# A change to a kernel

A Trainium2 kernel in Tile for eight cores. Each change is traced through the code before it is run; then its result is given, and at the end why.

## The inputs

From the reference program:

~~~python
kernel_name = 'mk_macaron_d1_jaxref_r4_000b4e'
~~~

The reference program's inputs, by name, type and shape, before any split over the cores:

~~~text
L0_attn_x: bfloat16 [4, 1024, 512]
L0_attn_wq: bfloat16 [512, 512]
L0_attn_wk: bfloat16 [512, 512]
L0_attn_wv: bfloat16 [512, 512]
L0_attn_wo: bfloat16 [512, 512]
L0_attn_inv_freq: bfloat16 [16]
L0_ffn_W1: bfloat16 [2048, 512]
L0_ffn_W2: bfloat16 [512, 2048]
L0_ffn_W3: bfloat16 [2048, 512]
~~~

## The kernel

This version passes the check below.

~~~python
import numpy as np
import concourse.bass as bass
from concourse import mybir
F32 = mybir.dt.float32
BF = mybir.dt.bfloat16
ALU = mybir.AluOpType
ACT = mybir.ActivationFunctionType
AX = mybir.AxisListType
ALL = (("core_a", "core_b", "hbm"))
GROUPS = [list(range(8))]
EPS = 1e-5
def input_shard_spec():
    r = (ALL, None)
    return {
        "L0_attn_x": (("core_a", "core_b"), "hbm", None),
        "L0_ffn_W1": r,
        "L0_ffn_W2": r,
        "L0_ffn_W3": r,
        "L0_attn_wq": r,
        "L0_attn_wk": r,
        "L0_attn_wv": r,
        "L0_attn_wo": r,
    }
def _had(n):
    h = np.array([[1.0]], dtype=np.float32)
    while h.shape[0] < n:
        h = np.block([[h, h], [h, -h]])
    return h
def kernel(tc, ins, outs):
    import ml_dtypes
    nc = tc.nc
    x, out = ins["L0_attn_x"], outs[0]
    W1, W2, W3 = ins["L0_ffn_W1"], ins["L0_ffn_W2"], ins["L0_ffn_W3"]
    wq, wk, wv, wo = (ins["L0_attn_" + n] for n in ("wq", "wk", "wv", "wo"))
    cn = np.concatenate([np.eye(128), _had(128) / 64], axis=1)
    consts_d = nc.inline_tensor(cn.astype(ml_dtypes.bfloat16), name="consts_c")
    r = np.arange(32)
    mask_np = np.where((r[:, None] // 2 % 2) == (r[None, :] // 2 % 2), 0.0, -1e30).astype(np.float32)
    mask_d = nc.inline_tensor(np.tile(mask_np, (4, 1)), name="mask_c")
    from contextlib import ExitStack
    es = ExitStack()
    with es:
        cst = es.enter_context(tc.tile_pool(name="cst", bufs=1))
        wrk = es.enter_context(tc.tile_pool(name="wrk", bufs=2))
        ps = es.enter_context(tc.tile_pool(name="ps", bufs=2, space=bass.MemoryType.PSUM))
        consts = cst.tile([128, 256], BF, name="consts")
        ident, had = consts[:, 0:128], consts[:, 128:256]
        mask = cst.tile([128, 32], F32, name="mask")
        w1s = cst.tile([128, 2, 512], BF, name="w1s")
        w3s = cst.tile([128, 2, 512], BF, name="w3s")
        w2s = cst.tile([64, 2048], BF, name="w2s")
        qks = cst.tile([128, 512], BF, name="qks")
        vos = cst.tile([128, 512], BF, name="vos")
        xall = cst.tile([128, 4, 512], BF, name="xall")
        xs = [xall[:, t, :] for t in range(4)]
        nhalf = cst.tile([128, 4], F32, name="nhalf")
        nc.vector.memset(nhalf[:], -0.5)
        warm = cst.tile([128, 4], F32, name="warm")
        nc.scalar.activation(warm[:], nhalf[:], ACT.Silu)
        w1v = W1[:, :].rearrange("(b p) k -> b p k", p=128)
        w3v = W3[:, :].rearrange("(b p) k -> b p k", p=128)
        xv = x[:, :, :].rearrange("a (t p) d -> (a t) p d", p=128)
        with tc.high_priority():
            nc.sync.dma_start(w1s[:, 0, :], w1v[0])
            nc.scalar.dma_start(consts[:], consts_d[:])
            nc.sync.dma_start(xall[:, 0, :], xv[0])
            nc.sync.dma_start(xall[:, 1, :], xv[1])
            nc.sync.dma_start(w3s[:, 0, :], w3v[0])
            nc.sync.dma_start(xall[:, 2, :], xv[2])
            nc.sync.dma_start(xall[:, 3, :], xv[3])
            nc.sync.dma_start(w1s[:, 1, :], w1v[1])
            nc.sync.dma_start(w3s[:, 1, :], w3v[1])
        mw1 = [cst.tile([128, 4, 128], BF, name=f"mw1{b}") for b in range(2)]
        mw3 = [cst.tile([128, 4, 128], BF, name=f"mw3{b}") for b in range(2)]
        aw1 = [cst.tile([128, 8, 4, 128], BF, name=f"aw1{b}") for b in range(2)]
        aw3 = [cst.tile([128, 8, 4, 128], BF, name=f"aw3{b}") for b in range(2)]
        mine2 = cst.tile([128, 16, 64], BF, name="mine2")
        allw2 = cst.tile([128, 8, 16, 64], BF, name="allw2")
        mina = [cst.tile([128, 4, 128], BF, name=f"mina{w}") for w in range(2)]
        alla = [cst.tile([128, 8, 4, 128], BF, name=f"alla{w}") for w in range(2)]
        vop = cst.tile([128, 512], BF, name="vop")
        def copy(eng, dst, src):
            return (nc.scalar.copy if eng == "a" else nc.vector.tensor_copy)(dst, src)
        def tr4(dst, src, eng, tag="tr", psv=None):
            p = ps.tile([128, 4, 128], BF, tag=tag)
            for c in range(4):
                nc.tensor.transpose(p[:, c, :], src[:, c * 128:(c + 1) * 128], ident)
            return copy(eng, dst, psv(p[:]) if psv else p[:])
        def norm(xins, tag):
            n = len(xins)
            st = wrk.tile([128, n, 6], F32, tag="st")
            mv = wrk.tile([128, n, 2], F32, tag="mv")
            rs = wrk.tile([128, n], F32, tag="rs")
            for i, xin in enumerate(xins):
                nc.vector.bn_stats(st[:, i, :], xin)
                nc.vector.bn_aggr(mv[:, i, :], st[:, i, :])
            nc.vector.tensor_scalar(mv[:, :, 1], mv[:, :, 1], EPS, None, ALU.add)
            nc.gpsimd.tensor_tensor(rs[:], mv[:, :, 1], nhalf[:, 0:n], ALU.pow)
            res = []
            for i, xin in enumerate(xins):
                xh = wrk.tile([128, 512], BF, tag=tag)
                nc.vector.tensor_scalar(xh[:], xin, mv[:, i, 0:1], rs[:, i:i + 1], ALU.subtract, ALU.mult)
                res.append(xh)
            return res
        C = float(np.sqrt(0.5))
        xT = [cst.tile([128, 4, 256], BF, name=f"xT{g}") for g in range(2)]
        hT = [cst.tile([128, 16, 256], BF, name=f"hT{g}") for g in range(2)]
        x1 = [cst.tile([128, 512], F32, name=f"x1{t}") for t in range(4)]
        x2 = [cst.tile([128, 512], F32, name=f"x2{t}") for t in range(4)]
        def gate(hdst, gp, up):
            sg = wrk.tile([128, 512], F32, tag="sg")
            nc.scalar.activation(sg[:], gp, ACT.Silu)
            nc.vector.scalar_tensor_tensor(hdst, up, C, sg[:], ALU.mult, ALU.mult)
        def down(h, tsl, acc, cols=slice(0, 8)):
            for i in range(16):
                g = 2 * (i % 8) + i // 8
                nc.tensor.matmul(acc, h[:, i, tsl], allw2[:, cols, g, :], start=(i == 0), stop=(i == 15))
        st = [dict() for _ in range(4)]
        def att_n(t):
            st[t]["a"] = wrk.tile([128, 4, 128], BF, tag="aT", name="aT")
            (xh,) = norm([x1[t][:]], "xh")
            tr4(st[t]["a"][:], xh, "a")
        def att_qkv(t):
            aT = st[t]["a"]
            gt = []
            for w in range(3):
                acc = ps.tile([128, 512], F32, tag="acc")
                for k in range(4):
                    c0 = (w % 2) * 64
                    nc.tensor.matmul(acc[:], aT[:, k, :], alla[w // 2][:, :, k, c0:c0 + 64], start=(k == 0), stop=(k == 3))
                nat = wrk.tile([128, 512], BF, tag="nat")
                nc.scalar.copy(nat[:], acc[:])
                G = wrk.tile([128, 16, 8, 2], F32, tag=f"G{w}")
                nc.vector.transpose(G[:].rearrange("q p h e -> q h p e"), nat[:].bitcast(F32))
                gt.append(G[:].rearrange("q p h e -> q (p h e)").bitcast(BF).rearrange("q (p r) -> q p r", r=32))
            st[t]["q"], st[t]["k"], vG = gt
            vP = wrk.tile([128, 16, 32], BF, tag="vP")
            nc.vector.transpose(vP[:], vG.rearrange("q p r -> q (p r)"))
            st[t]["v"] = vP
        def att_s(t):
            qG, kG = st[t]["q"], st[t]["k"]
            S = ps.tile([128, 16, 32], F32, tag="tr")
            for j in range(4):
                sl = slice(32 * j, 32 * j + 32)
                for p in range(16):
                    nc.tensor.matmul(S[sl, p, :], qG[sl, p, :],
                                     kG[sl, p, :], start=True, stop=True,
                                     tile_position=(32 * j, 32 * j))
            bc = [128, 16, 32]
            Sm = wrk.tile(bc, F32, tag="Sm")
            nc.vector.tensor_tensor(Sm[:], S[:], mask[:].unsqueeze(1).broadcast_to(bc), ALU.add)
            mx = wrk.tile([128, 16], F32, tag="mx")
            nc.vector.tensor_reduce(mx[:], Sm[:], AX.X, ALU.max)
            nc.vector.tensor_tensor(Sm[:], Sm[:], mx[:].unsqueeze(2).broadcast_to(bc), ALU.subtract)
            A = wrk.tile(bc, BF, tag="A")
            nc.scalar.activation(A[:], Sm[:], ACT.Exp, scale=float(1.0 / np.sqrt(32.0)))
            sm = wrk.tile([128, 16], F32, tag="sm")
            nc.vector.tensor_reduce(sm[:], A[:], AX.X, ALU.add)
            rc = wrk.tile([128, 16], F32, tag="rc")
            nc.vector.reciprocal(rc[:], sm[:])
            An = wrk.tile(bc, BF, tag="An")
            nc.vector.tensor_tensor(An[:], A[:], rc[:].unsqueeze(2).broadcast_to(bc), ALU.mult)
            AT = wrk.tile(bc, BF, tag="AT")
            nc.vector.transpose(AT[:], An[:])
            st[t]["A"] = AT
        def att_v(t):
            vP, AT = st[t]["v"], st[t]["A"]
            OT = ps.tile([128, 16, 32], F32, tag="tr")
            for j in range(4):
                sl = slice(32 * j, 32 * j + 32)
                for p in range(16):
                    nc.tensor.matmul(OT[sl, p, :], vP[sl, p, :], AT[sl, p, :], start=True, stop=True,
                                     tile_position=(32 * j, 32 * j))
            OG = wrk.tile([128, 8, 16, 4], BF, tag="OG")
            nc.scalar.copy(OG[:].rearrange("q h p e -> q p h e"), OT[:].rearrange("q p (h e) -> q p h e", e=4))
            On = wrk.tile([128, 512], BF, tag="On")
            nc.vector.transpose(On[:].bitcast(F32), OG[:].rearrange("q h p e -> q (h p e)").bitcast(F32))
            st[t]["O"] = On
        def att_ot(t):
            st[t]["oT"] = wrk.tile([128, 4, 128], BF, tag="oT", name="oT")
            tr4(st[t]["oT"][:], st[t]["O"], "a")
        def att_o(t):
            oT = st[t]["oT"]
            acc = ps.tile([128, 512], F32, tag="acc")
            for k in range(4):
                nc.tensor.matmul(acc[:], oT[:, k, :], alla[1][:, :, k, 64:128], start=(k == 0), stop=(k == 3))
            nc.vector.tensor_tensor(x2[t][:], acc[:], x1[t][:], ALU.add)
        def f2_norm(t):
            fT = wrk.tile([128, 4, 128], BF, tag="fT")
            (xh,) = norm([x2[t][:]], "xh")
            tr4(fT[:], xh, "a")
            st[t]["f"] = fT
            st[t]["h"] = wrk.tile([128, 16, 128], BF, tag="h2", name="h2")
        def ups(aw, p, src, n, q):
            nb = 512 // n
            for c in range(nb):
                i = q * nb + c
                for k in range(4):
                    nc.tensor.matmul(p[:, c, :], aw[i // 8][:, i % 8, k, :], src[:, k, :], start=(k == 0), stop=(k == 3))
        def up_tiles(n):
            return (ps.tile([128, 512 // n, n], F32, tag="g", name="gp"), ps.tile([128, 512 // n, n], F32, tag="u", name="up"))
        def flat2(a):
            return a.rearrange("p c n -> p (c n)")
        def f2_up(t, q):
            fT, h2 = st[t]["f"], st[t]["h"]
            gp, up = up_tiles(128)
            ups(aw1, gp, fT, 128, q)
            ups(aw3, up, fT, 128, q)
            gate(flat2(h2[:, q * 4:q * 4 + 4, :]), flat2(gp[:]), flat2(up[:]))
        ov = out[:, :, :].flatten_outer_dims().rearrange("(r t p) d -> t p r d", r=8, p=128)
        def send(dst, y, w):
            yg = wrk.tile([128, 8, w], BF, tag=f"yg{w}", name="yg")
            with tc.collective(replica_groups=GROUPS, shared_outs=[yg[:]], sems=1) as cc:
                cc.remote_dma_broadcast_einops(yg[:], y, remote_sem=cc.sems[0], repeat="R p f -> S p R f")
                cc.wait_inc(cc.sems[0], 16, acquire=[yg[:]])
            nc.sync.dma_start(dst, yg[:])
        def f2_down(t, c=0, n=8):
            sl, w = slice(c * 64, (c + n) * 64), n * 64
            acc = ps.tile([128, w], F32, tag="acc", name="acc")
            down(st[t]["h"], slice(0, 128), acc[:], slice(c, c + n))
            y = cst.tile([128, w], BF, name=f"y{t}{c}")
            nc.vector.tensor_tensor(y[:], acc[:], x2[t][:, sl], ALU.add)
            send(ov[t][:, :, sl], y[:], w)
        def f1_down(t):
            acc = ps.tile([128, 512], F32, tag="acc")
            down(hT[t // 2], slice(t % 2 * 128, t % 2 * 128 + 128), acc[:])
            nc.vector.tensor_tensor(x1[t][:], acc[:], xs[t], ALU.add)
        def f1_up(g, q):
            gp, up = up_tiles(256)
            ups(aw1, gp, xT[g], 256, q)
            ups(aw3, up, xT[g], 256, q)
            gate(flat2(hT[g][:, q * 2:q * 2 + 2, :]), flat2(gp[:]), flat2(up[:]))
        def flat(a, r):
            n = len(a.shape) - (2 if r else 1)
            names = " ".join("abc"[:n])
            pre = "p r " if r else "p "
            return a[:].rearrange(f"{pre}{names} -> {pre}({names})")
        pairs = [(aw1[0], mw1[0]), (aw3[0], mw3[0]), (aw1[1], mw1[1]), (aw3[1], mw3[1]), (alla[0], mina[0]), (allw2, mine2), (alla[1], mina[1])]
        with tc.manual_schedule(engines={mybir.EngineType.PE}):
            with tc.collective(replica_groups=GROUPS, shared_outs=[d[:] for d, _ in pairs], sems=len(pairs)) as cc:
                def bcast(i):
                    d, m = pairs[i]
                    cc.remote_dma_broadcast_einops(flat(d, True), flat(m, False), remote_sem=cc.sems[i], repeat="R p f -> S p R f")
                def landed(i):
                    cc.wait_inc(cc.sems[i], 16, acquire=[pairs[i][0][:]])
                def x_norm(g):
                    for t, xh in zip((2 * g, 2 * g + 1), norm([xs[2 * g], xs[2 * g + 1]], "xh")):
                        last = tr4(xT[g][:, :, t % 2 * 128:t % 2 * 128 + 128], xh, "va"[t % 2], "acc")
                    return last
                tr4(mw1[0][:], w1s[:, 0, :], "a")
                bcast(0)
                mw3c = tr4(mw3[0][:], w3s[:, 0, :], "a")
                bcast(1)
                last = x_norm(0)
                late = [nc.sync.dma_start(w2s[:], W2[:, :]),
                        nc.sync.dma_start(qks[0:64, :], wq[:, :]), nc.sync.dma_start(qks[64:128, :], wk[:, :]),
                        nc.sync.dma_start(vop[0:64, :], wv[:, :]), nc.sync.dma_start(vos[64:128, :], wo[:, :]),
                        nc.sync.dma_start(mask[:], mask_d[:])]
                tc.add_manual_dep(late[0].ins, mw3c.ins.name,
                                  mybir.DependencyInfo(mybir.DependencyClass.Sync, mybir.DependencyReason.DATA))
                for d0, d1 in zip(late, late[1:]):
                    tc.add_manual_dep(d1.ins, d0.ins.name,
                                      mybir.DependencyInfo(mybir.DependencyClass.NoSync, mybir.DependencyReason.DATA))
                tr4(mw1[1][:], w1s[:, 1, :], "a")
                bcast(2)
                tr4(mw3[1][:], w3s[:, 1, :], "v")
                bcast(3)
                landed(0)
                gu = [up_tiles(256) for _ in range(2)]
                for q in range(2):
                    ups(aw1, gu[q][0], xT[0], 256, q)
                x_norm(1)
                landed(1)
                w2p = ps.tile([128, 16, 64], BF, tag="tr")
                for b in range(16):
                    nc.tensor.transpose(w2p[:, b, :], w2s[:, b * 128:(b + 1) * 128], ident[0:64, 0:64])
                w2t = cst.tile([128, 16, 64], BF, name="w2t")
                nc.scalar.copy(w2t[:], w2p[:])
                gp, up = gu[0]
                ups(aw3, up, xT[0], 256, 0)
                gate(flat2(hT[0][:, 0:2, :]), flat2(gp[:]), flat2(up[:]))
                h0 = ps.tile([128, 512], F32, tag="acc")
                h1 = ps.tile([128, 512], F32, tag="acc")
                nc.tensor.matmul(h0[:], had, w2t[:, 0:8, :].rearrange("p b d -> p (b d)"), start=True, stop=True)
                nc.tensor.matmul(h1[:], had, w2t[:, 8:16, :].rearrange("p b d -> p (b d)"), start=True, stop=True)
                hA = wrk.tile([128, 16, 64], F32, tag="yg512")
                hB = wrk.tile([128, 16, 64], F32, tag="yg512")
                h0s = cst.tile([128, 512], F32, name="h0s")
                nc.scalar.copy(h0s[:], h0[:])
                nc.vector.tensor_tensor(hA[:, 0:8, :].rearrange("p b d -> p (b d)"), h0s[:], h1[:], ALU.add)
                nc.vector.tensor_tensor(hA[:, 8:16, :].rearrange("p b d -> p (b d)"), h0s[:], h1[:], ALU.subtract)
                src, dst = hA, hB
                for s in (4, 2, 1):
                    if s == 1:
                        dst = mine2
                    sv = src[:].rearrange("p (g two s) d -> p g two (s d)", two=2, s=s)
                    dv = dst[:].rearrange("p (g two s) d -> p g two (s d)", two=2, s=s)
                    nc.vector.tensor_tensor(dv[:, :, 0], sv[:, :, 0], sv[:, :, 1], ALU.add)
                    nc.gpsimd.tensor_tensor(dv[:, :, 1], sv[:, :, 0], sv[:, :, 1], ALU.subtract)
                    src, dst = dst, src
                gp, up = gu[1]
                ups(aw3, up, xT[0], 256, 1)
                gate(flat2(hT[0][:, 2:4, :]), flat2(gp[:]), flat2(up[:]))
                f1_up(0, 2)
                pair4 = "p k (w h d) -> p k w d h"
                tr4(mina[0][:].rearrange("p k (w d h) -> p k w d h", w=2, h=2), qks, "a",
                    psv=lambda p: p.rearrange(pair4, w=2, h=2))
                bcast(4)
                bcast(5)
                f1_up(0, 3)
                nc.gpsimd.tensor_copy(vop[64:128, :].rearrange("c (p d h) -> c p d h", d=32, h=2),
                                      vos[64:128, :].rearrange("c (p h d) -> c p d h", d=32, h=2))
                pv = ps.tile([128, 4, 128], BF, tag="tr", name="pv")
                for k in range(4):
                    nc.tensor.transpose(pv[:, k, :], vop[:, k * 128:k * 128 + 128], ident)
                nc.scalar.copy(mina[1][:, :, 0:64].rearrange("p k (d h) -> p k d h", h=2),
                               pv[:, :, 0:64].rearrange("p k (h d) -> p k d h", h=2))
                nc.vector.tensor_copy(mina[1][:, :, 64:128], pv[:, :, 64:128])
                bcast(6)
                landed(2)
                landed(3)
                for q in range(4, 8):
                    f1_up(0, q)
                f1_up(1, 0); f1_up(1, 1)
                landed(4)
                landed(5)
                landed(6)
        f1_down(0); f1_down(1)
        att_n(0); att_qkv(0); att_s(0); att_n(1); att_qkv(1); att_s(1)
        att_v(0); att_ot(0); att_o(0); att_v(1); att_ot(1); att_o(1)
        for q in range(2, 8):
            f1_up(1, q)
        f1_down(2); f1_down(3)
        f2_norm(0); f2_norm(1)
        att_n(2); att_qkv(2); att_s(2); att_n(3); att_qkv(3); att_s(3)
        att_v(2); att_ot(2); att_o(2); att_v(3); att_ot(3); att_o(3)
        for t in (0, 1):
            for q in range(4):
                f2_up(t, q)
            f2_down(t)
        f2_norm(2); f2_norm(3)
        with tc.manual_schedule(engines={mybir.EngineType.PE}):
            for q in range(4):
                f2_up(2, q)
            f2_up(3, 0)
            f2_down(2, 0, 4)
            f2_up(3, 1); f2_up(3, 2)
            f2_down(2, 4, 2)
            f2_up(3, 3)
            f2_down(2, 6, 2)
            f2_down(3, 0, 4); f2_down(3, 4, 2); f2_down(3, 6, 2)
~~~

## The check

Each version is built for the chip and then run in the instruction-level simulator with its race detector on. The run must end, and the outputs must be finite and agree with the reference within bounds. A version can fail by a data race, a semaphore race, a deadlock, NaN or inf, wrong values, a read of memory that it has not written, or a refusal by the build. The simulator fills memory that was never written with NaN and refuses most reads of bytes that still belong to an earlier tile. Tile gives a tile its slot at its first write; tiles of one tag take their slots in the order in which the code first writes them, while other ready work may be reordered; a deadlock over slots is found when the kernel is built.

## Change 1, to the kernel above

~~~diff
--- before.py
+++ after.py
@@ -53,6 +53,8 @@
         vos = cst.tile([128, 512], BF, name="vos")
         xall = cst.tile([128, 4, 512], BF, name="xall")
         xs = [xall[:, t, :] for t in range(4)]
+        zero = cst.tile([128, 512], BF, name="zero")
+        nc.vector.memset(zero[:], 0.0)
         nhalf = cst.tile([128, 4], F32, name="nhalf")
         nc.vector.memset(nhalf[:], -0.5)
         warm = cst.tile([128, 4], F32, name="warm")
@@ -66,8 +68,7 @@
             nc.sync.dma_start(xall[:, 0, :], xv[0])
             nc.sync.dma_start(xall[:, 1, :], xv[1])
             nc.sync.dma_start(w3s[:, 0, :], w3v[0])
-            nc.sync.dma_start(xall[:, 2, :], xv[2])
-            nc.sync.dma_start(xall[:, 3, :], xv[3])
+            nc.sync.dma_start(w2s[:], W2[:, :])
             nc.sync.dma_start(w1s[:, 1, :], w1v[1])
             nc.sync.dma_start(w3s[:, 1, :], w3v[1])
         mw1 = [cst.tile([128, 4, 128], BF, name=f"mw1{b}") for b in range(2)]
@@ -208,19 +209,20 @@
             ups(aw3, up, fT, 128, q)
             gate(flat2(h2[:, q * 4:q * 4 + 4, :]), flat2(gp[:]), flat2(up[:]))
         ov = out[:, :, :].flatten_outer_dims().rearrange("(r t p) d -> t p r d", r=8, p=128)
-        def send(dst, y, w):
-            yg = wrk.tile([128, 8, w], BF, tag=f"yg{w}", name="yg")
-            with tc.collective(replica_groups=GROUPS, shared_outs=[yg[:]], sems=1) as cc:
-                cc.remote_dma_broadcast_einops(yg[:], y, remote_sem=cc.sems[0], repeat="R p f -> S p R f")
-                cc.wait_inc(cc.sems[0], 16, acquire=[yg[:]])
-            nc.sync.dma_start(dst, yg[:])
-        def f2_down(t, c=0, n=8):
-            sl, w = slice(c * 64, (c + n) * 64), n * 64
-            acc = ps.tile([128, w], F32, tag="acc", name="acc")
-            down(st[t]["h"], slice(0, 128), acc[:], slice(c, c + n))
-            y = cst.tile([128, w], BF, name=f"y{t}{c}")
-            nc.vector.tensor_tensor(y[:], acc[:], x2[t][:, sl], ALU.add)
-            send(ov[t][:, :, sl], y[:], w)
+        pieces = [(0, 0, 8), (1, 0, 8), (2, 0, 8), (3, 0, 4), (3, 4, 4)]
+        ybuf = [cst.tile([128, n * 64], BF, name=f"y{t}{c}") for t, c, n in pieces]
+        yall = [cst.tile([128, 8, n * 64], BF, name=f"yg{t}{c}") for t, c, n in pieces]
+        def f2_down(j, blocks=None):
+            t, c, n = pieces[j]
+            b0, nb = blocks or (0, n)
+            acc = ps.tile([128, nb * 64], F32, tag="acc", name="acc")
+            down(st[t]["h"], slice(0, 128), acc[:], slice(c + b0, c + b0 + nb))
+            nc.vector.tensor_tensor(ybuf[j][:, b0 * 64:(b0 + nb) * 64], acc[:],
+                                    x2[t][:, (c + b0) * 64:(c + b0 + nb) * 64], ALU.add)
+        def f2_store(j):
+            t, c, n = pieces[j]
+            landed(first_piece + j)
+            nc.sync.dma_start(ov[t][:, :, c * 64:(c + n) * 64], yall[j][:])
         def f1_down(t):
             acc = ps.tile([128, 512], F32, tag="acc")
             down(hT[t // 2], slice(t % 2 * 128, t % 2 * 128 + 128), acc[:])
@@ -235,100 +237,105 @@
             names = " ".join("abc"[:n])
             pre = "p r " if r else "p "
             return a[:].rearrange(f"{pre}{names} -> {pre}({names})")
-        pairs = [(aw1[0], mw1[0]), (aw3[0], mw3[0]), (aw1[1], mw1[1]), (aw3[1], mw3[1]), (alla[0], mina[0]), (allw2, mine2), (alla[1], mina[1])]
+        pairs = [(aw1[0], mw1[0]), (aw3[0], mw3[0]), (aw1[1], mw1[1]), (aw3[1], mw3[1]), (allw2, mine2), (alla[0], mina[0]), (alla[1], mina[1])]
+        pairs += list(zip(yall, ybuf))
+        first_piece = len(pairs) - len(pieces)
+        cc = es.enter_context(tc.collective(replica_groups=GROUPS, shared_outs=[d[:] for d, _ in pairs], sems=len(pairs)))
+        def bcast(i):
+            d, m = pairs[i]
+            cc.remote_dma_broadcast_einops(flat(d, True), flat(m, False), remote_sem=cc.sems[i], repeat="R p f -> S p R f")
+        def landed(i):
+            cc.wait_inc(cc.sems[i], 16, acquire=[pairs[i][0][:]])
+        def x_norm(g):
+            for t, xh in zip((2 * g, 2 * g + 1), norm([xs[2 * g], xs[2 * g + 1]], "xh")):
+                tr4(xT[g][:, :, t % 2 * 128:t % 2 * 128 + 128], xh, "va"[t % 2], "acc")
+        def warm_up(n):
+            w = ps.tile([128, 512], F32, tag="u", name="w")
+            for _ in range(n):
+                nc.tensor.matmul(w[:], zero[:, 0:128], zero[:], start=True, stop=True)
+        DATA = mybir.DependencyReason.DATA
         with tc.manual_schedule(engines={mybir.EngineType.PE}):
-            with tc.collective(replica_groups=GROUPS, shared_outs=[d[:] for d, _ in pairs], sems=len(pairs)) as cc:
-                def bcast(i):
-                    d, m = pairs[i]
-                    cc.remote_dma_broadcast_einops(flat(d, True), flat(m, False), remote_sem=cc.sems[i], repeat="R p f -> S p R f")
-                def landed(i):
-                    cc.wait_inc(cc.sems[i], 16, acquire=[pairs[i][0][:]])
-                def x_norm(g):
-                    for t, xh in zip((2 * g, 2 * g + 1), norm([xs[2 * g], xs[2 * g + 1]], "xh")):
-                        last = tr4(xT[g][:, :, t % 2 * 128:t % 2 * 128 + 128], xh, "va"[t % 2], "acc")
-                    return last
-                tr4(mw1[0][:], w1s[:, 0, :], "a")
-                bcast(0)
-                mw3c = tr4(mw3[0][:], w3s[:, 0, :], "a")
-                bcast(1)
-                last = x_norm(0)
-                late = [nc.sync.dma_start(w2s[:], W2[:, :]),
-                        nc.sync.dma_start(qks[0:64, :], wq[:, :]), nc.sync.dma_start(qks[64:128, :], wk[:, :]),
-                        nc.sync.dma_start(vop[0:64, :], wv[:, :]), nc.sync.dma_start(vos[64:128, :], wo[:, :]),
-                        nc.sync.dma_start(mask[:], mask_d[:])]
-                tc.add_manual_dep(late[0].ins, mw3c.ins.name,
-                                  mybir.DependencyInfo(mybir.DependencyClass.Sync, mybir.DependencyReason.DATA))
-                for d0, d1 in zip(late, late[1:]):
-                    tc.add_manual_dep(d1.ins, d0.ins.name,
-                                      mybir.DependencyInfo(mybir.DependencyClass.NoSync, mybir.DependencyReason.DATA))
-                tr4(mw1[1][:], w1s[:, 1, :], "a")
-                bcast(2)
-                tr4(mw3[1][:], w3s[:, 1, :], "v")
-                bcast(3)
-                landed(0)
-                gu = [up_tiles(256) for _ in range(2)]
-                for q in range(2):
-                    ups(aw1, gu[q][0], xT[0], 256, q)
-                x_norm(1)
-                landed(1)
-                w2p = ps.tile([128, 16, 64], BF, tag="tr")
-                for b in range(16):
-                    nc.tensor.transpose(w2p[:, b, :], w2s[:, b * 128:(b + 1) * 128], ident[0:64, 0:64])
-                w2t = cst.tile([128, 16, 64], BF, name="w2t")
-                nc.scalar.copy(w2t[:], w2p[:])
-                gp, up = gu[0]
-                ups(aw3, up, xT[0], 256, 0)
-                gate(flat2(hT[0][:, 0:2, :]), flat2(gp[:]), flat2(up[:]))
-                h0 = ps.tile([128, 512], F32, tag="acc")
-                h1 = ps.tile([128, 512], F32, tag="acc")
-                nc.tensor.matmul(h0[:], had, w2t[:, 0:8, :].rearrange("p b d -> p (b d)"), start=True, stop=True)
-                nc.tensor.matmul(h1[:], had, w2t[:, 8:16, :].rearrange("p b d -> p (b d)"), start=True, stop=True)
-                hA = wrk.tile([128, 16, 64], F32, tag="yg512")
-                hB = wrk.tile([128, 16, 64], F32, tag="yg512")
-                h0s = cst.tile([128, 512], F32, name="h0s")
-                nc.scalar.copy(h0s[:], h0[:])
-                nc.vector.tensor_tensor(hA[:, 0:8, :].rearrange("p b d -> p (b d)"), h0s[:], h1[:], ALU.add)
-                nc.vector.tensor_tensor(hA[:, 8:16, :].rearrange("p b d -> p (b d)"), h0s[:], h1[:], ALU.subtract)
-                src, dst = hA, hB
-                for s in (4, 2, 1):
-                    if s == 1:
-                        dst = mine2
-                    sv = src[:].rearrange("p (g two s) d -> p g two (s d)", two=2, s=s)
-                    dv = dst[:].rearrange("p (g two s) d -> p g two (s d)", two=2, s=s)
-                    nc.vector.tensor_tensor(dv[:, :, 0], sv[:, :, 0], sv[:, :, 1], ALU.add)
-                    nc.gpsimd.tensor_tensor(dv[:, :, 1], sv[:, :, 0], sv[:, :, 1], ALU.subtract)
-                    src, dst = dst, src
-                gp, up = gu[1]
-                ups(aw3, up, xT[0], 256, 1)
-                gate(flat2(hT[0][:, 2:4, :]), flat2(gp[:]), flat2(up[:]))
-                f1_up(0, 2)
-                pair4 = "p k (w h d) -> p k w d h"
-                tr4(mina[0][:].rearrange("p k (w d h) -> p k w d h", w=2, h=2), qks, "a",
-                    psv=lambda p: p.rearrange(pair4, w=2, h=2))
-                bcast(4)
-                bcast(5)
-                f1_up(0, 3)
-                nc.gpsimd.tensor_copy(vop[64:128, :].rearrange("c (p d h) -> c p d h", d=32, h=2),
-                                      vos[64:128, :].rearrange("c (p h d) -> c p d h", d=32, h=2))
-                pv = ps.tile([128, 4, 128], BF, tag="tr", name="pv")
-                for k in range(4):
-                    nc.tensor.transpose(pv[:, k, :], vop[:, k * 128:k * 128 + 128], ident)
-                nc.scalar.copy(mina[1][:, :, 0:64].rearrange("p k (d h) -> p k d h", h=2),
-                               pv[:, :, 0:64].rearrange("p k (h d) -> p k d h", h=2))
-                nc.vector.tensor_copy(mina[1][:, :, 64:128], pv[:, :, 64:128])
-                bcast(6)
-                landed(2)
-                landed(3)
-                for q in range(4, 8):
-                    f1_up(0, q)
-                f1_up(1, 0); f1_up(1, 1)
-                landed(4)
-                landed(5)
-                landed(6)
+            warm_up(5)
+            tr4(mw1[0][:], w1s[:, 0, :], "a")
+            bcast(0)
+            warm_up(1)
+            mw3c = tr4(mw3[0][:], w3s[:, 0, :], "a")
+            bcast(1)
+            late = [nc.sync.dma_start(xall[:, 2, :], xv[2]), nc.sync.dma_start(xall[:, 3, :], xv[3]),
+                    nc.sync.dma_start(qks[0:64, :], wq[:, :]), nc.sync.dma_start(qks[64:128, :], wk[:, :]),
+                    nc.sync.dma_start(vop[0:64, :], wv[:, :]), nc.sync.dma_start(vos[64:128, :], wo[:, :]),
+                    nc.sync.dma_start(mask[:], mask_d[:])]
+            tc.add_manual_dep(late[0].ins, mw3c.ins.name, mybir.DependencyInfo(mybir.DependencyClass.Sync, DATA))
+            for d0, d1 in zip(late, late[1:]):
+                tc.add_manual_dep(d1.ins, d0.ins.name, mybir.DependencyInfo(mybir.DependencyClass.NoSync, DATA))
+            warm_up(1)
+            tr4(mw1[1][:], w1s[:, 1, :], "a")
+            bcast(2)
+            tr4(mw3[1][:], w3s[:, 1, :], "v")
+            bcast(3)
+            w2p = ps.tile([128, 16, 64], BF, tag="tr")
+            for b in range(16):
+                nc.tensor.transpose(w2p[:, b, :], w2s[:, b * 128:(b + 1) * 128], ident[0:64, 0:64])
+            x_norm(0)
+            w2t = cst.tile([128, 16, 64], BF, name="w2t")
+            nc.scalar.copy(w2t[:], w2p[:])
+            landed(0)
+            gu = [up_tiles(256) for _ in range(2)]
+            for q in range(2):
+                ups(aw1, gu[q][0], xT[0], 256, q)
+            landed(1)
+            h0 = ps.tile([128, 512], F32, tag="acc")
+            h1 = ps.tile([128, 512], F32, tag="acc")
+            nc.tensor.matmul(h0[:], had, w2t[:, 0:8, :].rearrange("p b d -> p (b d)"), start=True, stop=True)
+            nc.tensor.matmul(h1[:], had, w2t[:, 8:16, :].rearrange("p b d -> p (b d)"), start=True, stop=True)
+            hA = wrk.tile([128, 16, 64], F32, tag="h2")
+            hB = wrk.tile([128, 16, 64], F32, tag="h2")
+            h0s = cst.tile([128, 512], F32, name="h0s")
+            nc.scalar.copy(h0s[:], h0[:])
+            nc.vector.tensor_tensor(hA[:, 0:8, :].rearrange("p b d -> p (b d)"), h0s[:], h1[:], ALU.add)
+            nc.vector.tensor_tensor(hA[:, 8:16, :].rearrange("p b d -> p (b d)"), h0s[:], h1[:], ALU.subtract)
+            src, dst = hA, hB
+            for s in (4, 2, 1):
+                if s == 1:
+                    dst = mine2
+                sv = src[:].rearrange("p (g two s) d -> p g two (s d)", two=2, s=s)
+                dv = dst[:].rearrange("p (g two s) d -> p g two (s d)", two=2, s=s)
+                nc.vector.tensor_tensor(dv[:, :, 0], sv[:, :, 0], sv[:, :, 1], ALU.add)
+                nc.gpsimd.tensor_tensor(dv[:, :, 1], sv[:, :, 0], sv[:, :, 1], ALU.subtract)
+                src, dst = dst, src
+            bcast(4)
+            for q in range(2):
+                gp, up = gu[q]
+                ups(aw3, up, xT[0], 256, q)
+                gate(flat2(hT[0][:, q * 2:q * 2 + 2, :]), flat2(gp[:]), flat2(up[:]))
+            f1_up(0, 2)
+            tr4(mina[0][:].rearrange("p k (w d h) -> p k w d h", w=2, h=2), qks, "a",
+                psv=lambda p: p.rearrange("p k (w h d) -> p k w d h", w=2, h=2))
+            bcast(5)
+            f1_up(0, 3)
+            nc.gpsimd.tensor_copy(vop[64:128, :].rearrange("c (p d h) -> c p d h", d=32, h=2),
+                                  vos[64:128, :].rearrange("c (p h d) -> c p d h", d=32, h=2))
+            pv = ps.tile([128, 4, 128], BF, tag="tr", name="pv")
+            for k in range(4):
+                nc.tensor.transpose(pv[:, k, :], vop[:, k * 128:k * 128 + 128], ident)
+            nc.scalar.copy(mina[1][:, :, 0:64].rearrange("p k (d h) -> p k d h", h=2),
+                           pv[:, :, 0:64].rearrange("p k (h d) -> p k d h", h=2))
+            nc.vector.tensor_copy(mina[1][:, :, 64:128], pv[:, :, 64:128])
+            bcast(6)
+            landed(2)
+            landed(3)
+            for q in range(4, 6):
+                f1_up(0, q)
+            x_norm(1)
+            for q in range(6, 8):
+                f1_up(0, q)
+            landed(4)
+            landed(5)
+            landed(6)
         f1_down(0); f1_down(1)
         att_n(0); att_qkv(0); att_s(0); att_n(1); att_qkv(1); att_s(1)
         att_v(0); att_ot(0); att_o(0); att_v(1); att_ot(1); att_o(1)
-        for q in range(2, 8):
+        for q in range(8):
             f1_up(1, q)
         f1_down(2); f1_down(3)
         f2_norm(0); f2_norm(1)
@@ -338,14 +345,22 @@
             for q in range(4):
                 f2_up(t, q)
             f2_down(t)
+            bcast(first_piece + t)
         f2_norm(2); f2_norm(3)
         with tc.manual_schedule(engines={mybir.EngineType.PE}):
             for q in range(4):
                 f2_up(2, q)
-            f2_up(3, 0)
-            f2_down(2, 0, 4)
-            f2_up(3, 1); f2_up(3, 2)
-            f2_down(2, 4, 2)
-            f2_up(3, 3)
-            f2_down(2, 6, 2)
-            f2_down(3, 0, 4); f2_down(3, 4, 2); f2_down(3, 6, 2)
+            f2_up(3, 0); f2_up(3, 1)
+            f2_down(2, (0, 6))
+            f2_up(3, 2); f2_up(3, 3)
+            f2_down(2, (6, 2))
+            f2_store(0)
+            bcast(first_piece + 2)
+            f2_store(1)
+            f2_down(3)
+            bcast(first_piece + 3)
+            f2_store(2)
+            f2_down(4)
+            bcast(first_piece + 4)
+            f2_store(3)
+            f2_store(4)
~~~

### Trace

1. The hunks, in order:
   - A `zero` tile of 1024 B per partition is added, with a vector memset.
   - The early loads swap `xv[2]` and `xv[3]` for `w2s`.
   - `send` and its `yg` tags go. `pieces`, `ybuf`, `yall` (all in `cst`) and `f2_store` arrive.
   - `pairs` swaps entries 4 and 5 and gains five. One `cc` with 12 semaphores is opened in `es`. `warm_up` uses PSUM tag "u".
   - The body is reordered: `w2p` moves early, `hA` and `hB` move to tag "h2", `x_norm(1)` moves late, and `f1_up(1, 0..1)` moves out.
   - The tail uses `f2_down(j, blocks)`, `bcast` and `f2_store`.

2. `warm_up(5)` writes `w` (512 fp32, 2048 B, one bank) with `start=True` from `zero`. Its only operand is written by `nc.vector.memset(zero[:], 0.0)`, an earlier tracked write. The tag "u" has two slots. Three `w` tiles are written before `gu`'s `up` tiles, nothing reads them, and each is released after its last matmul. PSUM holds tags tr, acc, g and u, two slots each, so eight banks, unchanged. This is harmless.

3. Do the moved loads still precede their reads? `w2s` is loaded before the transposes of `w2p`. `xall[:, 2, :]` and `xall[:, 3, :]` are `late[0]` and `late[1]`, held behind `mw3c`, which needs only `w3s[:, 0, :]` and PE. `x_norm(1)` is the first reader, after `f1_up(0, 5)`. The other reader is `f1_down(2)`. The chain has no edge back to PE work after `mw3c`, so no cycle forms here.

4. Slot order in PSUM "acc": the two `tr4` tiles of `x_norm(0)`, then `h0`, `h1`, then the two tiles of `x_norm(1)`. `h0` takes its slot once the first copy into `xT[0]` is done, and PE issues those transposes earlier. `x_norm(1)` takes the slots of `h0` and `h1`, whose readers are `h0s` and the two vector ops. None of these waits on later PE work. For tags "g" and "u", `gu[0]` and `gu[1]` fill two slots each. `f1_up(0, 2)` needs `gu[0]` released, and `gate` for q=0 comes before it. That closes.

5. Tag "h2": `hA` and `hB` are 16*64*4 = 4096 B, and the later h2 is 16*128*2 = 4096 B. The butterfly runs s=4 hA to hB, s=2 hB to hA, s=1 hA to `mine2`. Afterwards both are dead. `st[0]["h"]` and `st[1]["h"]` take the slots at their first `gate`, and tile 2 follows `f2_down(0)`. The order stays consistent.

6. Indices of `pairs`: 0..3 are weights, 4 is `(allw2, mine2)`, 5 is `alla[0]`, 6 is `alla[1]`, and 7..11 are the pieces, so `first_piece = 12 - 5 = 7`. `bcast(4)` follows the `mine2` writes, `bcast(5)` the `mina[0]` copy, and `bcast(6)` both `mina[1]` copies. Each semaphore is raised by one broadcast and met by one `landed` with 16. No destination is reused, so a peer's early write finds no older data in `yall`. This holds.

7. The tail by hand:
   - j=0 and 1 use 512 columns.
   - `f2_down(2, (0, 6))` gives acc 384 fp32, `cols` 0..6 and `ybuf[2][:, 0:384]`. Then `(6, 2)` fills 384:512. `bcast(9)` follows both.
   - j=3 is `(3, 0, 4)`: 256 columns from 0.
   - j=4 is `(3, 4, 4)`: `x2[3][:, 256:512]`.
   - `f2_store(4)` writes columns 256:512 of `ov[3]`.

   All columns of all four t are stored. `flat(yall[j], True)` sees n=1, "p r a", which is legal. Is there a wait cycle between cores? `landed(7)` comes after every core's `bcast(7)` in the code, and likewise for 8 to 11. None is found.

8. Closing order: `cc` is entered into `es` after the pools, so it exits first. What the collective's exit does is not printed.

9. SBUF space is the remaining question, because `yall` is 3*8192 + 2*4096 = 32768 B in `cst`. It replaces 2*(8192+4096+2048) = 28672 B of `yg` slots. `zero` adds 1024 and `ybuf` equals the old `y` tiles at 4096. The net growth is 5120 B per partition, so the sum is needed.

10. `cst`, running totals in bytes: consts and mask 640; w1s, w3s 4736; w2s 8832; qks, vos 10880; xall 14976; nhalf, warm (32 each, padded) 15040; mw1, mw3 19136; aw1, aw3 51904; mine2 53952; allw2 70336; mina 72384; alla 88768; vop 89792; xT 93888; hT 110272; x1, x2 126656; w2t, h0s 130752; zero 131776; ybuf 135872; yall 168640.

11. `wrk`, one buffer: st, mv, rs 128 (padded to 64, 32, 32); xh 1152; sg 3200; aT 4224; nat 5248; G0..G2 8320; vP 9344; Sm 11392; mx, sm, rc 11584; A, An, AT, OG, On, oT, fT 18752; h2 22848. Two buffers make 45696. Every one of these tags takes two slots, and tiles of one tag share the slots, so none of this falls away.

12. The total is 168640 + 45696 = 214336 B. The Trainium skill's SBUF page gives 224 KiB active, less 16 KiB of DMA descriptor scratch, hence about 208 KiB, or 212992 B. The new total is 1344 B over. The version before was 214336 - 5120 = 209216 B, 3776 B under, which agrees with its passing. Could lifetimes save it? `cst` has `bufs=1` with a distinct name per tile, so each keeps its own slot, and no printed line frees one to another name. Small padding differences (about 100 B) do not cover 1344.

13. Weighing: data flow, slots, semaphores and indices trace clean. The one finding is space, certain on every schedule if the usable limit is 212992 B. The figure is stated as approximate, so some doubt stays. The forecast is that the build refuses the kernel for lack of SBUF, before anything runs.

Verdict before the run: the build refuses it (chance of passing: 24 in 100).

### Result

The version was refused by the build.

~~~text
ValueError: Not enough space for pool "wrk" with 44.625 kb per partition, max_allocated=0 in MemoryType.SB. There was 43.15625 kb per partition left
Pool allocated at kernel.py:62
~~~

## Trying a fix

Step 12 found this fault. The message's 44.625 kb for "wrk" is step 11's 45696 B; 43.15625 kb left is 44192 B. The pool is therefore 1504 B short, against the trace's 1344 B. Moving the 2048 B `h0s` from `cst` into the equal-sized "sg" slots covers it.

~~~diff
--- before.py
+++ after.py
@@ -291,5 +291,5 @@
             hA = wrk.tile([128, 16, 64], F32, tag="h2")
             hB = wrk.tile([128, 16, 64], F32, tag="h2")
-            h0s = cst.tile([128, 512], F32, name="h0s")
+            h0s = wrk.tile([128, 512], F32, tag="sg", name="h0s")
             nc.scalar.copy(h0s[:], h0[:])
             nc.vector.tensor_tensor(hA[:, 0:8, :].rearrange("p b d -> p (b d)"), h0s[:], h1[:], ALU.add)
~~~

`cst` falls by 2048 B and `wrk` stays at 45696 B, so 544 B remain. `h0s` is written before the first `gate`, and its two vector readers need only `h0` and `h1`, so its "sg" slot is freed without waiting for later PE work. The remaining risk is a second fault that the refusal hid, such as one in the single long-lived collective; the traced order shows none. Chance of passing: 84 in 100.

The patched version passed the check.

The run confirms that space was the only obstacle the check met. It does not itemise the 544 B, and the patched version was not run on a chip. The patch cures the fault and keeps the whole change. It gives up a little freedom: the second `gate` reuses the "sg" slot of `h0s` and waits for its readers. "need only `h0` and `h1`" is false: `hA` must also have its "h2" slot.

## Why change 1 failed

The deciding rule is Tile's: a tag takes one set of `bufs` slots sized to its largest tile, so `cst`, with a name per tile, keeps every tile's bytes. The message supplies the limit. Before the change, the send buffers rotated through two slots per width in `wrk`: 28672 B of `yg` slots, against 32768 B of `yall` afterwards, with `zero` adding 1024 B. That kept the version before within the space.

On a chip. The build refuses this version, so no program exists and nothing reaches a chip.

The trace in hindsight. The forecast was right, by the right cause. Steps 9 to 12 decided it. The totals for `cst` and `wrk` and the growth of 5120 B hold.

Step 12 is false in "1344 B over": the message gives 1504 B. With `cst` at 168640 B, the space in the message is 160 B below the 212992 B that the step used, and no printed line itemises the difference. By the same 160 B, "3776 B under" is too high: the version before had 3616 B spare.

Step 3 is false in "needs only `w3s[:, 0, :]` and PE": `mw3c` is itself a scalar copy, and the transposes it reads also need `ident` from `consts`. Step 3 is also false in "The other reader is `f1_down(2)`": `f1_down(3)` reads `xs[3]` too, and it also comes after the loads.

The result settles step 13's doubt about the approximate limit. Step 8 left the collective's exit open; the patched version keeps that structure and passes. The trace named no second fault, and the run of the patched version showed none.

To carry over. When buffers move from a rotating pool with shared tags into a `bufs=1` pool with one name per tile, add up both pools in bytes against the usable space per partition. Removing the old tags does not by itself pay for the new tiles.
